# Causal mask for the row-max scores moved from a PE accumulation to a fused VectorE mask-and-reduce, with the LSTM gate scratch sharing a buffer

A Trainium2 kernel in raw Bass, reviewed for correctness before it was run.

## The reference

~~~python
import numpy as np
import jax
import jax.numpy as jnp
def _softmax(x, axis=-1):
    return jax.nn.softmax(x, axis=axis)
def _gelu(x):
    return jax.nn.gelu(x, approximate=True)
def _silu(x):
    return jax.nn.silu(x)
def _sigmoid(x):
    return jax.nn.sigmoid(x)
def _layernorm(x, axis=-1, eps=1e-05):
    m = jnp.mean(x, axis=axis, keepdims=True)
    v = jnp.var(x, axis=axis, keepdims=True)
    return (x - m) / jnp.sqrt(v + eps)
def _scatter_add(tgt, idx, src, axis=0):
    return tgt.at[idx].add(src)
def _segment_sum(src, seg, n):
    return jax.ops.segment_sum(src, seg, n)
kernel_name = 'mk_adaln_d1_jaxref_r8_4ab6e0'
def setup_inputs(seed: int=0):
    np.random.seed(seed)
    _w = jnp.asarray
    def _L0_attn_setup():
        import jax, jax.numpy as jnp
        import numpy as np
        D_MODEL = 128
        NUM_HEADS = 16
        D_K = D_MODEL // NUM_HEADS
        BATCH, SEQ = (2, 256)
        key = jax.random.key(seed)
        k = jax.random.split(key, 5)
        std = np.sqrt(2.0 / (D_MODEL + D_MODEL)).astype(np.float32)
        return {'x': jax.random.normal(k[0], (BATCH, SEQ, D_MODEL), dtype=jnp.float32), 'WQ': jax.random.normal(k[1], (D_MODEL, D_MODEL), dtype=jnp.float32) * std, 'WK': jax.random.normal(k[2], (D_MODEL, D_MODEL), dtype=jnp.float32) * std, 'WV': jax.random.normal(k[3], (D_MODEL, D_MODEL), dtype=jnp.float32) * std, 'WO': jax.random.normal(k[4], (D_MODEL, D_MODEL), dtype=jnp.float32) * std}
    _L0_attn_in = _L0_attn_setup()
    def _L0_ffn_setup():
        import jax, jax.numpy as jnp
        import numpy as np
        from jax import lax
        T, B, I, M, O = (32, 64, 128, 128, 128)
        def _xavier(key, shape):
            fan_out, fan_in = shape
            limit = float(np.sqrt(6.0 / (fan_in + fan_out)))
            return jax.random.uniform(key, shape, jnp.float32, -limit, limit)
        key = jax.random.key(seed)
        ks = jax.random.split(key, 9)
        x = jax.random.normal(ks[0], (T, B, I), jnp.float32)
        return {'x': x, 'wf': _xavier(ks[1], (M, I)), 'uf': _xavier(ks[2], (M, M)), 'bf': jnp.zeros((M,), jnp.float32), 'wi': _xavier(ks[3], (M, I)), 'ui': _xavier(ks[4], (M, M)), 'bi': jnp.zeros((M,), jnp.float32), 'wc': _xavier(ks[5], (M, I)), 'uc': _xavier(ks[6], (M, M)), 'bc': jnp.zeros((M,), jnp.float32), 'wo': _xavier(ks[7], (O, I)), 'uo': _xavier(ks[8], (O, M)), 'bo': jnp.zeros((O,), jnp.float32), 'in_c': jnp.zeros((M,), jnp.float32)}
    _L0_ffn_in = _L0_ffn_setup()
    _L0_c = _w((lambda *s: np.random.randn(*s).astype(np.float32) * 0.05)(4, 128))
    _L0_wmod = _w((lambda *s: np.random.randn(*s).astype(np.float32) * 0.05)(128, 6 * 128) * 128 ** (-0.5))
    _d = {'L0_attn_x': _L0_attn_in['x'], 'L0_attn_WQ': _L0_attn_in['WQ'], 'L0_attn_WK': _L0_attn_in['WK'], 'L0_attn_WV': _L0_attn_in['WV'], 'L0_attn_WO': _L0_attn_in['WO'], 'L0_ffn_wf': _L0_ffn_in['wf'], 'L0_ffn_uf': _L0_ffn_in['uf'], 'L0_ffn_bf': _L0_ffn_in['bf'], 'L0_ffn_wi': _L0_ffn_in['wi'], 'L0_ffn_ui': _L0_ffn_in['ui'], 'L0_ffn_bi': _L0_ffn_in['bi'], 'L0_ffn_wc': _L0_ffn_in['wc'], 'L0_ffn_uc': _L0_ffn_in['uc'], 'L0_ffn_bc': _L0_ffn_in['bc'], 'L0_ffn_wo': _L0_ffn_in['wo'], 'L0_ffn_uo': _L0_ffn_in['uo'], 'L0_ffn_bo': _L0_ffn_in['bo'], 'L0_ffn_in_c': _L0_ffn_in['in_c'], 'L0_c': _L0_c, 'L0_wmod': _L0_wmod}
    _x0 = _d['L0_attn_x']
    _d['L0_attn_x'] = jax.random.normal(jax.random.fold_in(jax.random.key(seed), 1), (4, 512, 128), dtype=_x0.dtype)
    del _x0
    return _d
def reference(L0_attn_x, L0_attn_WQ, L0_attn_WK, L0_attn_WV, L0_attn_WO, L0_ffn_wf, L0_ffn_uf, L0_ffn_bf, L0_ffn_wi, L0_ffn_ui, L0_ffn_bi, L0_ffn_wc, L0_ffn_uc, L0_ffn_bc, L0_ffn_wo, L0_ffn_uo, L0_ffn_bo, L0_ffn_in_c, L0_c, L0_wmod):
    def _L0_attn_ref(x, WQ, WK, WV, WO):
        import jax, jax.numpy as jnp
        import numpy as np
        D_MODEL = 128
        NUM_HEADS = 16
        D_K = D_MODEL // NUM_HEADS
        BATCH, SEQ = (2, 256)
        B, S, E = x.shape
        mask = jnp.where(jnp.triu(jnp.ones((S, S), dtype=bool), k=1), -jnp.inf, 0.0).astype(x.dtype)
        def heads(W):
            return (x @ W).reshape(B, S, NUM_HEADS, D_K).transpose(0, 2, 1, 3)
        Q, K, V = (heads(WQ), heads(WK), heads(WV))
        score = jnp.einsum('bhqd,bhkd->bhqk', Q, K) / jnp.sqrt(jnp.asarray(D_K, x.dtype))
        score = score + mask
        score = score - jnp.max(score, axis=-1, keepdims=True)
        score = jnp.exp(score)
        score = score / jnp.sum(score, axis=-1, keepdims=True)
        out = jnp.einsum('bhqk,bhkd->bhqd', score, V)
        out = out.transpose(0, 2, 1, 3).reshape(B, S, E)
        return out @ WO
    def _L0_ffn_ref(x, wf, uf, bf, wi, ui, bi, wc, uc, bc, wo, uo, bo, in_c):
        import jax, jax.numpy as jnp
        import numpy as np
        from jax import lax
        T, B, I, M, O = (32, 64, 128, 128, 128)
        def _xavier(key, shape):
            fan_out, fan_in = shape
            limit = float(np.sqrt(6.0 / (fan_in + fan_out)))
            return jax.random.uniform(key, shape, jnp.float32, -limit, limit)
        batch = x.shape[1]
        c0 = jnp.broadcast_to(in_c, (batch, in_c.shape[0]))
        def step(c, xt):
            ft = jax.nn.sigmoid(xt @ wf.T + c @ uf.T + bf)
            it = jax.nn.sigmoid(xt @ wi.T + c @ ui.T + bi)
            gt = jnp.tanh(xt @ wc.T + c @ uc.T + bc)
            c = ft * c + it * gt
            return (c, None)
        c_final, _ = lax.scan(step, c0, x)
        h = jnp.tanh(jnp.einsum('tbi,oi->tbo', x, wo) + c_final @ uo.T + bo)
        return h
    x = L0_attn_x
    mod = (_silu(L0_c) @ L0_wmod).reshape(L0_c.shape[0], 6, 1, -1)
    sa, ca, ga, sb, cb, gb = (mod[:, 0], mod[:, 1], mod[:, 2], mod[:, 3], mod[:, 4], mod[:, 5])
    ga = (2 * (ga >= 0) - 1) * jnp.maximum(jnp.abs(ga), 0.25)
    gb = (2 * (gb >= 0) - 1) * jnp.maximum(jnp.abs(gb), 0.25)
    h = _layernorm(x, axis=-1) * (1 + ca) + sa
    x = x + ga * _L0_attn_ref(h, L0_attn_WQ, L0_attn_WK, L0_attn_WV, L0_attn_WO)
    h = _layernorm(x, axis=-1) * (1 + cb) + sb
    x = x + gb * _L0_ffn_ref(h, L0_ffn_wf, L0_ffn_uf, L0_ffn_bf, L0_ffn_wi, L0_ffn_ui, L0_ffn_bi, L0_ffn_wc, L0_ffn_uc, L0_ffn_bc, L0_ffn_wo, L0_ffn_uo, L0_ffn_bo, L0_ffn_in_c)
    return x
_drawn_inputs = setup_inputs
def setup_inputs(seed=0):
    import zlib
    import numpy as np
    out = dict(_drawn_inputs(seed))
    spreads = {'L0_ffn_bf': (0.0, 2.0),
     'L0_ffn_bi': (0.0, 2.0),
     'L0_ffn_bc': (0.0, 0.792),
     'L0_ffn_bo': (0.0, 0.495),
     'L0_ffn_in_c': (0.0, 0.8)}
    factors = {'L0_ffn_wf': 3.248, 'L0_ffn_uf': 6.904, 'L0_ffn_ui': 4.824}
    for name, (base, spread) in spreads.items():
        noise = np.random.default_rng([zlib.crc32(name.encode()), seed]).standard_normal(out[name].shape)
        drawn = base * np.exp(spread * noise) if base else spread * noise
        out[name] = jnp.asarray(drawn.astype(out[name].dtype))
    for name, factor in factors.items():
        out[name] = (out[name] * factor).astype(out[name].dtype)
    return out
~~~

## The kernel before

This version passed the check below.

Parts that the change does not touch are left out, as marked.

~~~python
from contextlib import ExitStack
import concourse.bass as bass
from concourse import mybir
F32 = mybir.dt.float32
BF16 = mybir.dt.bfloat16
ALU = mybir.AluOpType
ACT = mybir.ActivationFunctionType
AX_X = mybir.AxisListType.X
P = 128
B, S, D = 4, 512, 128
H = 16
DK = D // H
NT = S // P
HG = 4
GB = H // HG
G = B * GB
NBANK = 10
SCALE = float(DK) ** -0.5
EPS = 1e-5
MASKED = -3.0e38
TWO_ONES = 1.001937866210938
Q_PART = (0, 0, 0, 1, 1, 2)
K_PART = (0, 1, 2, 0, 1, 0)
MAX_ROW = DK * len(Q_PART)
CW = 32
EXP_LAG, PV_LAG = 18, 30
def work_order():
    work = [(-58, "crow", 0), (-49, "silu", 0), (-48, "mod", 0), (-28, "wide", 0), (-24, "ga", 0), (-23, "floor", 0)]
    work += [(1, "bias", 0), (3, "w_in", 0), (6, "w_state", 0)]
    for b in range(B):
# ... lines 31 to 33 left out
        work += [(e + 4, "aggr1", b), (e + 17, "lnT1", b), (e + 20, "q", b), (e + 21, "mid_q", b), (e + 23, "k", b)]
        work += [(e + 24, "mid_k", b), (e + 25 if b < 2 else t - 22, "stack", b), (t - (29, 49, 13, 13)[b], "v", b)]
        work += [(t + 75 + i, "stat2", NT * b + i) for i in range(NT)] + [(t + 83 + i, "apply2", NT * b + i) for i in range(NT)]
        work += [(t + 71, "attnT", b), (t + 74, "wo", b), (t + 79, "aggr2", b)]
# ... lines 38 to 45 left out
WORK = work_order()
STEPS = range(WORK[0][0], WORK[-1][0] + 1)
SHARED = ("crow", "mod", "bias", "w_in", "w_state", "ga", "lnT1", "q", "k", "v", "maxT", "outT", "attnT", "wo", "lnT2",
          "gate_f", "gate_i", "gate_c")
LAST_SHARED = [("lnT2", B - 1), ("last_h", B - 1), ("last_y", B - 1)]
SHARED_AT = {w: n for n, w in enumerate([w[1:] for w in WORK if w[1] in SHARED] + LAST_SHARED)}
NORMS = [(w[1][-1], w[2]) for w in WORK if w[1] in ("aggr1", "aggr2")]
def work_at(t):
    return [w[1:] for w in WORK if w[0] == t]
def attention_at(t, lag):
    g, k = divmod(t - lag, NBANK)
    return (g, k) if 0 <= g < G else None
def exp_bank(k):
    pair, j = divmod(k, NBANK // 2)
    a, b = 2 * pair, 2 * pair + 1
    return ([(a, 0, 0, 512)], [(b, 0, 0, 512)], [(a, 1, 0, 384), (a, 3, 384, 128)],
            [(b, 1, 0, 384), (b, 3, 384, 128)], [(a, 2, 0, 256), (b, 2, 256, 256)])[j]
def max_bank(k):
    pair, j = divmod(k, NBANK // 2)
    a, b = 2 * pair, 2 * pair + 1
    return ([(a, 3, 0, 512)], [(b, 3, 0, 512)], [(a, 2, 0, 384), (a, 0, 384, 128)],
            [(b, 2, 0, 384), (b, 0, 384, 128)], [(a, 1, 0, 256), (b, 1, 256, 256)])[j]
def strip(h, j):
    return next((k, c0) for k in range(NBANK) for hh, jj, c0, _ in exp_bank(k) if (hh, jj) == (h, j))
def adaln_block(nc, x, WQ, WK, WV, WO, wf, uf, bf, wi, ui, bi, wc, uc, bc, wo, uo, bo, in_c, c, wmod, out):
    ctx = ExitStack()
    with ctx:
        def sb(name, shape, dt=F32):
            return ctx.enter_context(nc.sbuf_tensor(name, shape, dt))
        def sem(name):
            return ctx.enter_context(nc.semaphore(name))
        parts_dram = nc.dram_tensor("parts", [B, 2, 3, DK, H, S], BF16, kind="Internal")
        x_sb = sb("x_sb", [P, B, NT, D])
        x2_sb = sb("x2_sb", [P, B, NT, D])
        w_qkv = sb("w_qkv", [P, 3, D])
        wo_sb = sb("wo_sb", [P, D])
        wo_gated = sb("wo_gated", [P, B, D])
        ffn_w = sb("ffn_w", [P, 8, D])
        ffn_wT = sb("ffn_wT", [P, 8, D])
        wmod_sb = sb("wmod_sb", [P, 6 * D])
        c_rows = sb("c_rows", [B, D])
        c_cols = sb("c_cols", [P, B])
        bias_rows = sb("bias_rows", [5, D])
        bias_cols = sb("bias_cols", [P, 5])
        half_bias = sb("half_bias", [P, 2])
        silu_sb = sb("silu_sb", [P, 3, B])
        silu_wide = sb("silu_wide", [P, B, P])
        mod = sb("mod", [P, 6, B])
        gb_sb = sb("gb_sb", [P, 3, B])
        ga_sb = sb("ga_sb", [P, 3, B * D])
        ident = sb("ident", [P, P])
        ident_b = sb("ident_b", [P, P], BF16)
        mask2 = sb("mask2", [P, 2, P], BF16)
        m_half = sb("m_half", [P, NT])
        two_ones = sb("two_ones", [P, 1])
        stats = sb("stats", [P, 2, NT, 6])
        meanvar = sb("meanvar", [P, 2, NT, 2])
        rstd = sb("rstd", [P, 2, 2, NT])
        z_sb = sb("z_sb", [P, 2, NT, D])
        hT = sb("hT", [P, S])
        h2T = sb("h2T", [P, B, S])
        rem = sb("rem", [P, 2, S])
        parts = sb("parts_sb", [P, 2, 3, S], BF16)
        Qst = sb("Qst", [P, 2, H, S], BF16)
        Kst = sb("Kst", [P, 2, H, S], BF16)
        Vst = sb("Vst", [P, 2, NT, H, CW])
        negm = sb("negm", [P, 2, HG, NT])
        mrest = sb("mrest", [P, HG * NT])
        mparts = sb("mparts", [P, 2, 3, HG * NT], BF16)
        mrow = sb("mrow", [3 * HG * NT, 2, P], BF16)
        Pr = sb("Pr", [P, 2, NBANK, 512])
        oT = sb("oT", [P, 2, S])
        recip = sb("recip", [P, NT * HG])
        attn = sb("attn", [P, NT, D])
        attnT = sb("attnT", [P, S])
        gates = sb("gates", [P, 3, S])
        fc = sb("fc", [P, S])
        ig = sb("ig", [P, S])
        state2 = sb("state2", [P, S])
        h_out, hg = Pr[:, 0, 0:B], Pr[:, 0, B:2 * B]
        y_sb = Pr[:, 1, 0:B].rearrange("p b (i d) -> p b i d", i=NT)
        def bank(name):
            return ctx.enter_context(nc.psum_tensor(name, [P, 512], F32))
        ps_max = [bank(f"ps_max{n}") for n in range(3)]
        ps_exp = [bank(f"ps_exp{n}") for n in range(2)]
        ps_out = bank("ps_out")
        ps_shared = [bank(f"ps_shared{n}") for n in range(2)]
        ps_gate = ps_max
        ps_h = [ps_exp[0], ps_exp[1], ps_out, ps_shared[SHARED_AT["last_h", B - 1] % 2]]
        ps_y = [*ps_max, ps_shared[SHARED_AT["last_y", B - 1] % 2]]
        x_in = [sem(f"x_in{b}") for b in range(B)]
        c_in, bias_in, wmod_in, w_in, ffnw_in, wo_in = (sem(n) for n in ("c_in", "bias_in", "wmod_in", "w_in", "ffnw_in", "wo_in"))
        ident_made, consts_made, qst_clear, kst_set, v_ones = (sem(n) for n in ("ident_made", "consts_made", "qst_clear", "kst_set", "v_ones"))
        shared_filled = sem("shared_filled")
        shared_drained = [sem("shared_drained0"), sem("shared_drained1")]
        max_filled, max_drained = sem("max_filled"), sem("max_drained")
        exp_filled, exp_drained = sem("exp_filled"), sem("exp_drained")
        masked = sem("masked")
        out_filled, out_drained = sem("out_filled"), sem("out_drained")
        max_split, mrow_stored = sem("max_split"), [sem("mrow_in0"), sem("mrow_in1")]
        parts_hi, parts_mid, parts_lo = sem("parts_hi"), sem("parts_mid"), sem("parts_lo")
        parts_out = [[sem(f"parts_out_{o}{p}") for p in range(3)] for o in "qk"]
        stack_in = [sem("stack_in0"), sem("stack_in1")]
        first_heads_in = sem("first_heads_in")
        ln_tile, ln_stats, ln_rstd, ln_z = (sem(n) for n in ("ln_tile", "ln_stats", "ln_rstd", "ln_z"))
        silu_tanh, silu_ready, mod_ready = sem("silu_tanh"), sem("silu_ready"), sem("mod_ready")
        wo_ready, wide_ready = sem("wo_ready"), sem("wide_ready")
# ... lines 153 to 167 left out
        RUNS = [(0, 3), (3, 2), (5, 1)]
        def stacks_ready(eng, g):
            b = g // GB
            if g == 0:
                eng.wait_ge(first_heads_in, 16 * 6)
            else:
                eng.wait_ge(stack_in[b % 2], stacks_loaded(b))
        block = ctx.enter_context(nc.Block())
        @block.sync
        def _(sp):
            def store_part(b, part):
                for op in range(2):
                    sp.wait_ge((parts_hi, parts_mid, parts_lo)[part], 2 * b + op + 1)
                    sp.dma_start(parts_dram[b, op, part].rearrange("d h s -> h d s"), parts[:, op, part]).then_inc(parts_out[op][part], 16)
            def load_run(b, op, run, h0, h1, done):
                t, many = RUNS[run]
                rows, part = slice(DK * t, DK * (t + many)), run if op == 0 else many - 1
                sp.wait_ge(parts_out[op][part], 16 * (b + 1))
                if op == 0:
                    src = parts_dram[b, 0, run, :, h0:h1].rearrange("d h s -> d (h s)").unsqueeze(0).broadcast_to([many, DK, (h1 - h0) * S])
                else:
                    src = parts_dram[b, 1, 0:many, :, h0:h1].rearrange("t d h s -> (t d) (h s)")
                sp.dma_start((Qst, Kst)[op][rows, b % 2, h0:h1], src).then_inc(done, 16)
            def load_high_middle(b, h0, h1, done):
                for op, run in ((0, 0), (1, 2), (0, 1), (1, 1)):
                    load_run(b, op, run, h0, h1, done)
            def load_low(b, h0, h1, done):
                for op, run in ((0, 2), (1, 0)):
                    load_run(b, op, run, h0, h1, done)
            sp.dma_start(x_sb[:, 0], x[0].rearrange("(i p) d -> p i d", p=P)).then_inc(x_in[0], 16)
            for n, w in enumerate((WQ, WK, WV)):
                sp.dma_start(w_qkv[:, n], w[:, :]).then_inc(w_in, 16)
            sp.dma_start(x_sb[:, 1], x[1].rearrange("(i p) d -> p i d", p=P)).then_inc(x_in[1], 16)
            sp.dma_start(wo_sb[:], WO[:, :]).then_inc(wo_in, 16)
            for n, v in enumerate((bf, bi, bc, bo, in_c)):
                sp.dma_start(bias_rows[n:n + 1, :], v.rearrange("(a n) -> a n", a=1)).then_inc(bias_in, 16)
            for i, w in enumerate((wf, wi, wc, wo, uf, ui, uc, uo)):
                sp.dma_start(ffn_w[:, i], w[:, :]).then_inc(ffnw_in, 16)
            for t in STEPS:
                for kind, n in work_at(t):
                    if kind == "stack":
# ... lines 209 to 213 left out
                        if n < 2:
                            sp.wait_ge(qst_clear, n + 1)
                            sp.wait_ge(kst_set, n + 1)
                        else:
                            sp.wait_ge(exp_filled, NBANK * GB * (n - 1))
                            sp.dma_start(Qst[MAX_ROW:MAX_ROW + 3, n % 2], Qst[96:99, n % 2]).then_inc(stack_in[n % 2], 16)
                        first, done = (HG, first_heads_in) if n == 0 else (H, stack_in[n % 2])
                        load_high_middle(n, 0, first, done)
                        store_part(n, 2)
                        load_low(n, 0, first, done)
                        if n == 0:
                            load_high_middle(n, first, H, stack_in[0])
                            load_low(n, first, H, stack_in[0])
                    elif kind == "maxT":
                        wait_drained(sp, "maxT", n)
                        if n >= 2:
                            sp.wait_ge(mrow_stored[n % 2], 16 * (n // 2))
                        b, h = n // GB, HG * (n % GB)
                        sp.dma_start(Qst[MAX_ROW:MAX_ROW + 3, b % 2, h:h + HG, :], mrow[:, n % 2]).then_inc(mrow_stored[n % 2], 16)
            for b in range(B):
                sp.wait_ge(y_ready, b + 1)
                sp.dma_start(out[b].rearrange("(i p) d -> p i d", p=P), y_sb[:, b]).then_inc(y_out, 16)
            sp.wait_ge(y_out, 16 * B)
        @block.gpsimd
        def _(pool):
            steps = [0]
            def link(ins):
                steps[0] += 1
                ins.then_inc(pool_step, 1)
                pool.wait_ge(pool_step, steps[0])
            nc.gpsimd.memset(two_ones[:], TWO_ONES).then_inc(pair_made, 1)
            link(nc.gpsimd.memset(ident[:], 0.0))
            nc.gpsimd.affine_select(out=ident[:], in_=ident[:], compare_op=ALU.not_equal, fill=1.0, base=0,
                                    pattern=[[-1, P]], channel_multiplier=1).then_inc(ident_made, 1)
            nc.gpsimd.memset(Qst[:, 0].rearrange("p h s -> p (h s)").bitcast(F32), 0.0).then_inc(qst_clear, 1)
            nc.gpsimd.memset(m_half[:], -0.5).then_inc(small_made, 1)
            pool.wait_ge(small_made, 1)
            for t in STEPS:
                for kind, n in work_at(t):
                    if kind in ("aggr1", "aggr2"):
                        m = NORMS.index((kind[-1], n))
                        pool.wait_ge(ln_stats, m + 1)
                        link(nc.gpsimd.tensor_scalar(rstd[:, m % 2, 0], meanvar[:, m % 2, :, 1], EPS, None, ALU.add))
                        nc.gpsimd.tensor_tensor(out=rstd[:, m % 2, 1], in0=rstd[:, m % 2, 0], in1=m_half[:],
                                                op=ALU.pow).then_inc(ln_rstd, 1)
                        if (kind, n) == ("aggr1", 0):
                            link(nc.gpsimd.memset(mask2[:], 0.0))
                            nc.gpsimd.tensor_copy(ident_b[:], ident[:])
                            nc.gpsimd.affine_select(out=mask2[:], in_=mask2[:], compare_op=ALU.is_ge, fill=MASKED, base=0,
                                                    pattern=[[0, 2], [-1, P]], channel_multiplier=1).then_inc(consts_made, 1)
                            link(nc.gpsimd.memset(Vst[:], 0.0))
                            nc.gpsimd.memset(Vst[:, :, :, :, DK:DK + 1], 1.0).then_inc(v_ones, 1)
                            nc.gpsimd.memset(Qst[:, 1].rearrange("p h s -> p (h s)").bitcast(F32), 0.0).then_inc(qst_clear, 1)
                    elif kind in ("mid_q", "mid_k"):
                        op = "qk".index(kind[-1])
                        pool.wait_ge(parts_mid, 2 * n + op + 1)
                        nc.gpsimd.tensor_tensor(out=parts[:, op, 2], in0=rem[:, op], in1=parts[:, op, 1],
                                                op=ALU.subtract).then_inc(parts_lo, 1)
                    elif kind == "max_parts":
                        pool.wait_ge(max_drained, NBANK * (n + 1))
                        if n >= 2:
                            wait_filled(pool, "maxT", n - 2)
                        if n:
                            pool.wait_ge(max_split, n)
                        m, mp = negm[:, n % 2].rearrange("p h i -> p (h i)"), mparts[:, n % 2]
                        link(nc.gpsimd.tensor_copy(mp[:, 0], m))
                        link(nc.gpsimd.tensor_tensor(out=mrest[:], in0=m, in1=mp[:, 0], op=ALU.subtract))
                        link(nc.gpsimd.tensor_copy(mp[:, 1], mrest[:]))
                        nc.gpsimd.tensor_tensor(out=mp[:, 2], in0=mrest[:], in1=mp[:, 1], op=ALU.subtract).then_inc(max_split, 1)
                at = attention_at(t, EXP_LAG)
                if at and at[1] % 5 == 4:
                    g, k = at
                    pool.wait_ge(exp_drained, NBANK * g + k + 1)
                    first = Pr[:, g % 2, k - 4:k]
                    for blocks in (first[:, :, 0:P], first[:, 2:4, 384:512],
                                   Pr[:, g % 2, k].rearrange("p (h q) -> p h q", h=2)[:, :, 0:P]):
                        last = nc.gpsimd.affine_select(out=blocks, in_=blocks, compare_op=ALU.is_ge, fill=0.0, base=0,
                                                       pattern=[[0, blocks.shape[1]], [1, P]], channel_multiplier=-1)
                    last.then_inc(masked, 1)
        @block.scalar
        def _(act):
            def tanh_gate(out_, src, i):
                return nc.scalar.activation(out_, src, ACT.Tanh, scale=0.5 if i < 2 else 1.0,
                                            bias=half_bias[:, i:i + 1] if i < 2 else bias_cols[:, 2:3])
            act.dma_start(c_rows[:], c[:, :]).then_inc(c_in, 16)
            act.dma_start(wmod_sb[:], wmod[:, :]).then_inc(wmod_in, 16)
            nc.scalar.preload_act_table(ACT.Exp)
            def set_key_rows(b):
                act.wait_ge(pair_made, 1)
                nc.scalar.activation(Kst[:, b].rearrange("p h s -> p (h s)").bitcast(F32),
                                     two_ones[:, 0:1].broadcast_to([P, H * S // 2]), ACT.Copy).then_inc(kst_set, 1)
            for t in STEPS:
                for kind, n in work_at(t):
# ... lines 307 to 315 left out
                    if kind == "crow":
                        nc.scalar.activation(c_cols[:], src[:, 0:B], ACT.Copy).then_inc(done, 1)
                        wait_drained(act, kind, n)
                        nc.scalar.activation(silu_sb[:, 0], c_cols[:], ACT.Tanh, scale=0.5).then_inc(silu_tanh, 1)
                        set_key_rows(0)
                    elif kind == "bias":
                        nc.scalar.activation(bias_cols[:], src[:, 0:5], ACT.Copy).then_inc(done, 1)
                        wait_drained(act, kind, n)
                        nc.scalar.activation(half_bias[:], bias_cols[:, 0:2], ACT.Copy, scale=0.5).then_inc(act_step, 1)
                    elif kind == "w_in":
                        nc.scalar.activation(ffn_wT[:, 0:4].rearrange("p n m -> p (n m)"), src[:], ACT.Copy).then_inc(done, 1)
                    elif kind == "w_state":
                        nc.scalar.activation(ffn_wT[:, 4:8].rearrange("p n m -> p (n m)"), src[:], ACT.Copy, scale=0.5).then_inc(done, 1)
                    elif kind == "lnT1":
                        act.wait_ge(mod_ready, 1)
# ... lines 331 to 365 left out
                if at:
# ... lines 367 to 369 left out
                    act.wait_ge(exp_filled, NBANK * g + k + 1)
                    nc.scalar.activation(Pr[:, g % 2, k], ps_exp[(NBANK * g + k) % 2][:], ACT.Exp, scale=SCALE).then_inc(exp_drained, 1)
            n = B - 1
            wait_filled(act, "lnT2", n)
# ... lines 374 to 383 left out
        def _(dve):
            steps = [0]
            def link(ins):
                steps[0] += 1
                ins.then_inc(dve_step, 1)
# ... lines 389 to 394 left out
            def times_forget():
                nc.vector.scalar_tensor_tensor(out=fc[:], in0=gates[:, 0], scalar=1.0, in1=state2[:],
                                               op0=ALU.add, op1=ALU.mult).then_inc(forget_ready, 1)
            def new_state(n):
                link(nc.vector.scalar_tensor_tensor(out=ig[:], in0=gates[:, 1], scalar=1.0, in1=gates[:, 2], op0=ALU.add, op1=ALU.mult))
                dve.wait_ge(forget_ready, n + 1)
                nc.vector.scalar_tensor_tensor(out=state2[:], in0=fc[:], scalar=0.5, in1=ig[:], op0=ALU.mult,
                                               op1=ALU.add).then_inc(state_ready, 1)
            for t in STEPS:
                for kind, n in work_at(t):
# ... lines 405 to 407 left out
                    if kind == "silu":
                        dve.wait_ge(silu_tanh, 1)
                        link(nc.vector.scalar_tensor_tensor(out=silu_sb[:, 1], in0=silu_sb[:, 0], scalar=1.0, in1=c_cols[:],
                                                            op0=ALU.add, op1=ALU.mult))
                        nc.vector.tensor_scalar(silu_sb[:, 2], silu_sb[:, 1], 0.5, None, ALU.mult).then_inc(silu_ready, 1)
                    elif kind == "mod":
                        nc.vector.tensor_copy(mod[:].rearrange("p m b -> p (m b)"), src[:, 0:6 * B]).then_inc(done, 1)
                        wait_drained(dve, kind, n)
                        for m in (1, 4):
                            last = nc.vector.tensor_scalar(mod[:, m], mod[:, m], 1.0, None, ALU.add)
                        last.then_inc(mod_ready, 1)
                    elif kind == "wide":
# ... lines 420 to 423 left out
                        signed_floor(gb_sb[:, 2], mod[:, 5], gb_sb[:, 0], gb_sb[:, 1])
                        nc.vector.memset(state2[:], 0.0).then_inc(state_ready, 1)
                    elif kind == "bias":
                        dve.wait_ge(state_ready, 1)
                        wait_drained(dve, kind, n)
                        nc.vector.tensor_scalar(state2[:], state2[:], bias_cols[:, 4:5], 2.0, ALU.add, ALU.mult).then_inc(state_ready, 1)
                    elif kind == "ga":
                        nc.vector.tensor_copy(ga_sb[:, 0], src[:]).then_inc(done, 1)
                    elif kind == "floor":
                        wait_drained(dve, "ga", n)
# ... lines 434 to 438 left out
                    elif kind in ("stat1", "stat2"):
                        b, i = divmod(n, NT)
                        m = NORMS.index((kind[-1], b))
                        if i == 0 and kind == "stat1":
                            dve.wait_ge(x_in[b], 16)
                        if i == 0 and kind == "stat2":
                            wait_drained(dve, "wo", b)
                        if i == 0 and m >= 2:
                            dve.wait_ge(ln_rstd, m - 1)
                        src = x_sb if kind == "stat1" else x2_sb
                        nc.vector.bn_stats(stats[:, m % 2, i], src[:, b, i]).then_inc(ln_tile, 1)
                    elif kind in ("aggr1", "aggr2"):
                        m = NORMS.index((kind[-1], n))
                        dve.wait_ge(ln_tile, NT * (m + 1))
                        for i in range(NT):
                            last = nc.vector.bn_aggr(meanvar[:, m % 2, i], stats[:, m % 2, i])
                        last.then_inc(ln_stats, 1)
                    elif kind in ("apply1", "apply2"):
                        b, i = divmod(n, NT)
                        m = NORMS.index((kind[-1], b))
                        src = x_sb if kind == "apply1" else x2_sb
                        if i == 0:
                            dve.wait_ge(ln_rstd, m + 1)
                            if m >= 2:
                                wait_filled(dve, "lnT" + NORMS[m - 2][0], NORMS[m - 2][1])
                        nc.vector.tensor_scalar(z_sb[:, m % 2, i], src[:, b, i], meanvar[:, m % 2, i, 0:1],
                                                rstd[:, m % 2, 1, i:i + 1], ALU.subtract, ALU.mult).then_inc(ln_z, 1)
                    elif kind in ("q", "k"):
                        op = "qk".index(kind)
                        dve.wait_ge(parts_hi, 2 * n + op + 1)
                        if n:
                            dve.wait_ge(parts_lo, 2 * n)
                        nc.vector.tensor_tensor(out=rem[:, op], in0=shared_bank(kind, n)[:], in1=parts[:, op, 0],
                                                op=ALU.subtract).then_inc(drained_by(kind, n), 1)
                    elif kind in ("mid_q", "mid_k"):
                        op = "qk".index(kind[-1])
                        wait_drained(dve, kind[-1], n)
                        if n:
                            dve.wait_ge(parts_out[op][1], 16 * n)
                            dve.wait_ge(parts_out[op][2], 16 * n)
                        nc.vector.tensor_copy(parts[:, op, 1], rem[:, op]).then_inc(parts_mid, 1)
                    elif kind == "outT":
                        prod = src[:].rearrange("p (i c v) -> p i c v", i=NT, v=CW)
                        if n and n % GB == 0:
                            wait_filled(dve, "attnT", n // GB - 1)
                        if n:
                            wait_drained(dve, "outT", n - 1)
                        r = recip[:].rearrange("p (i c) -> p i c", i=NT)
                        link(nc.vector.reciprocal(r, prod[:, :, :, DK]))
                        h = HG * DK * (n % GB)
                        nc.vector.tensor_tensor(out=attn[:, :, h:h + HG * DK].rearrange("p i (c v) -> p i c v", v=DK),
                                                in0=prod[:, :, :, 0:DK], in1=r.unsqueeze(3).broadcast_to([P, NT, HG, DK]),
                                                op=ALU.mult).then_inc(done, 1)
                    elif kind == "wo":
                        nc.vector.tensor_tensor(out=x2_sb[:, n].rearrange("p i d -> p (i d)"), in0=src[:],
                                                in1=x_sb[:, n].rearrange("p i d -> p (i d)"), op=ALU.add).then_inc(done, 1)
                    elif kind == "forget":
                        dve.wait_ge(state_ready, n + 2)
                        wait_drained(dve, "gate_f", n)
                        times_forget()
                    elif kind == "state":
                        wait_drained(dve, "gate_i", n)
                        wait_drained(dve, "gate_c", n)
                        new_state(n)
                at = attention_at(t, 0)
                if at:
                    g, k = at
                    if k == 0 and g >= 2:
                        dve.wait_ge(max_split, g - 1)
                    dve.wait_ge(max_filled, NBANK * g + k + 1)
                    pb = ps_max[(NBANK * g + k) % 3]
                    m = negm[:, g % 2]
                    tiles = max_bank(k)
                    if tiles[0][3] == tiles[-1][3]:
                        h0, i = tiles[0][:2]
                        nc.vector.tensor_reduce(out=m[:, h0:h0 + len(tiles), i], in_=pb[:].rearrange("p (h k) -> p h k", h=len(tiles)),
                                                axis=AX_X, op=ALU.max, negate=True).then_inc(max_drained, 1)
                    else:
                        for h, i, c0, w in tiles:
                            last = nc.vector.tensor_reduce(out=m[:, h, i:i + 1], in_=pb[:, c0:c0 + w], axis=AX_X, op=ALU.max, negate=True)
                        last.then_inc(max_drained, 1)
            dve.wait_ge(state_ready, B + 1)
            dve.wait_ge(gate_ready, 1)
            times_forget()
            dve.wait_ge(gate_ready, 3)
            new_state(B - 1)
            for t in range(B + 1):
                if t < B:
                    dve.wait_ge(h_ready, t + 1)
                    nc.vector.tensor_scalar(hg[:, t], h_out[:, t], gb_sb[:, 2, t:t + 1], None, ALU.mult).then_inc(hg_ready, 1)
                if t:
                    dve.wait_ge(y_filled, t)
                    nc.vector.tensor_tensor(out=y_sb[:, t - 1].rearrange("p i d -> p (i d)"), in0=ps_y[t - 1][:],
                                            in1=x2_sb[:, t - 1].rearrange("p i d -> p (i d)"), op=ALU.add).then_inc(y_ready, 1)
        @block.tensor
        def _(pe):
            def fills(ins):
                ins.then_inc(shared_filled, 1)
            def take_shared(kind, n):
                at = SHARED_AT[kind, n]
                if at >= 2:
                    pe.wait_ge(shared_drained[at % 2], at // 2)
                return shared_bank(kind, n)
            def transpose_norm(which, n):
                m = NORMS.index((which, n))
                pb = take_shared("lnT" + which, n)
                for i in range(NT):
                    pe.wait_ge(ln_z, NT * m + i + 1)
                    last = nc.tensor.transpose(pb[:, P * i:P * (i + 1)], z_sb[:, m % 2, i], ident[:])
                fills(last)
            for t in STEPS:
                at = attention_at(t, 0)
                if at:
                    g, k = at
                    b, h0 = g // GB, HG * (g % GB)
                    if k == 0:
                        stacks_ready(pe, g)
                        pe.wait_ge(consts_made, 1)
                    n = NBANK * g + k
                    if n >= 3:
                        pe.wait_ge(max_drained, n - 2)
                    pb = ps_max[n % 3]
                    for first, (h, i, c0, w) in enumerate(max_bank(k)):
                        nc.tensor.matmul(pb[:, c0:c0 + w], Qst[:, b % 2, h0 + h, P * i:P * (i + 1)], Kst[:, b % 2, h0 + h, 0:w],
                                         start=first == 0, stop=False, skip_group_check=True)
                    if k % 5 < 2:
                        diag, rhs = pb[:, 384:512], mask2[:, 0]
                    elif k % 5 < 4:
                        diag, rhs = pb[:, 256:512], mask2[:].rearrange("p a k -> p (a k)")
                    else:
                        diag, rhs = pb[:].rearrange("p (a k) -> p a k", a=2)[:, :, P:2 * P], mask2[:]
                    nc.tensor.matmul(diag, ident_b[:], rhs, start=False, stop=True, skip_group_check=True).then_inc(max_filled, 1)
                for kind, n in work_at(t):
                    if kind not in SHARED:
                        continue
                    if kind in ("lnT1", "lnT2"):
                        transpose_norm(kind[-1], n)
                        continue
                    pb = take_shared(kind, n)
                    if kind == "crow":
                        pe.wait_ge(ident_made, 1)
                        pe.wait_ge(c_in, 16)
                        fills(nc.tensor.transpose(pb[:, 0:B], c_rows[:, :], ident[0:B, 0:B]))
                    elif kind == "bias":
                        pe.wait_ge(bias_in, 16 * 5)
                        fills(nc.tensor.transpose(pb[:, 0:5], bias_rows[:, :], ident[0:5, 0:5]))
                    elif kind in ("w_in", "w_state"):
                        pe.wait_ge(ffnw_in, 16 * 8)
                        for i in range(4):
                            last = nc.tensor.transpose(pb[:, P * i:P * (i + 1)], ffn_w[:, 4 * (kind == "w_state") + i], ident[:])
                        fills(last)
                    elif kind == "mod":
                        pe.wait_ge(silu_ready, 1)
                        pe.wait_ge(wmod_in, 16)
                        for m in range(6):
                            last = nc.tensor.matmul(pb[:, m * B:(m + 1) * B], wmod_sb[:, m * D:(m + 1) * D], silu_sb[:, 2], start=True, stop=True)
                        fills(last)
                    elif kind == "ga":
                        pe.wait_ge(wide_ready, 1)
                        for b in range(B):
                            last = nc.tensor.matmul(pb[:, b * D:(b + 1) * D], silu_wide[:, b], wmod_sb[:, 2 * D:3 * D], start=True, stop=True)
                        fills(last)
                    elif kind in ("q", "k"):
                        wait_drained(pe, "lnT1", n)
                        pe.wait_ge(w_in, 16 * 3)
                        fills(nc.tensor.matmul(pb[:], w_qkv[:, "qk".index(kind)], hT[:], start=True, stop=True))
                    elif kind == "v":
                        for i in range(NT):
                            last = nc.tensor.matmul(pb[:, P * i:P * (i + 1)], hT[:, P * i:P * (i + 1)], w_qkv[:, 2], start=True, stop=True)
                        fills(last)
                    elif kind == "maxT":
                        pe.wait_ge(max_split, n + 1)
                        fills(nc.tensor.transpose(pb[0:3 * HG * NT, 0:P // 2].bitcast(BF16),
                                                  mparts[:, n % 2].rearrange("p t m -> p (t m)"), ident_b[:]))
                    elif kind == "outT":
                        pe.wait_ge(out_drained, n + 1)
                        for i in range(NT):
                            last = nc.tensor.transpose(pb[:, P * i:P * (i + 1)], oT[:, n % 2, P * i:P * (i + 1)], ident[:])
                        fills(last)
                    elif kind == "attnT":
                        wait_drained(pe, "outT", GB * n + GB - 1)
                        for i in range(NT):
                            last = nc.tensor.transpose(pb[:, P * i:P * (i + 1)], attn[:, i], ident[:])
                        fills(last)
                    elif kind == "wo":
                        wait_drained(pe, "attnT", n)
                        pe.wait_ge(wo_ready, 1)
                        for i in range(NT):
                            last = nc.tensor.matmul(pb[:, P * i:P * (i + 1)], attnT[:, P * i:P * (i + 1)], wo_gated[:, n], start=True, stop=True)
                        fills(last)
                    else:
                        i = "fic".index(kind[-1])
                        pe.wait_ge(state_ready, n + 2)
# ... lines 632 to 651 left out
                if at and at[1] in (0, 2, 4, 6):
# ... lines 653 to 663 left out
                    if j == NT - 1:
                        last.then_inc(out_filled, 1)
            pe.wait_ge(max_drained, NBANK * G)
            pe.wait_ge(state_ready, B + 1)
            for i in range(3):
# ... lines 669 to 675 left out
            for i in range(3):
                nc.tensor.matmul(ps_gate[i][:], ffn_wT[:, i], h2T[:, B - 1], start=False, stop=True).then_inc(gate_filled, 1)
            take_shared("last_h", B - 1)
            nc.tensor.matmul(ps_h[B - 1][:], ffn_wT[:, 3], h2T[:, B - 1], start=True, stop=False)
            pe.wait_ge(state_ready, B + 2)
            for t in range(B):
                nc.tensor.matmul(ps_h[t][:], ffn_wT[:, 7], state2[:], start=False, stop=True).then_inc(h_filled, 1)
            for t in range(B):
                pe.wait_ge(hg_ready, t + 1)
# ... lines 685 to 687 left out
_INS = ["L0_attn_x", "L0_attn_WQ", "L0_attn_WK", "L0_attn_WV", "L0_attn_WO", "L0_ffn_wf", "L0_ffn_uf", "L0_ffn_bf",
        "L0_ffn_wi", "L0_ffn_ui", "L0_ffn_bi", "L0_ffn_wc", "L0_ffn_uc", "L0_ffn_bc", "L0_ffn_wo", "L0_ffn_uo",
        "L0_ffn_bo", "L0_ffn_in_c", "L0_c", "L0_wmod"]
def kernel(**inputs):
# ... lines 692 to 696 left out
    for name in _INS:
        a = np.ascontiguousarray(inputs[name])
        arrays[f"in_{name}"] = a
        args.append(nc.dram_tensor(f"in_{name}", a.shape, mybir.dt.from_np(a.dtype), kind="ExternalInput").ap())
    out = nc.dram_tensor("out", (B, S, D), F32, kind="ExternalOutput").ap()
# ... lines 702 to 705 left out
~~~

## The change

The row-max pass added the causal mask with an extra identity matmul into each score bank, then reduced the bank on VectorE. This version drops that matmul. VectorE adds a window of one wide mask, negates and reduces in a single `tensor_tensor_reduce` per tile, which relieves TensorE. `fc` and `ig` move into the finished `ga_sb` slots to make SBUF room for the wider mask and the discarded elementwise output.

~~~diff
--- before.py
+++ after.py
@@ -94,9 +94,10 @@
         gb_sb = sb("gb_sb", [P, 3, B])
         ga_sb = sb("ga_sb", [P, 3, B * D])
         ident = sb("ident", [P, P])
         ident_b = sb("ident_b", [P, P], BF16)
-        mask2 = sb("mask2", [P, 2, P], BF16)
+        mask = sb("mask", [P, S], BF16)
+        masked_scores = sb("masked_scores", [P, S], BF16)
         m_half = sb("m_half", [P, NT])
         two_ones = sb("two_ones", [P, 1])
         stats = sb("stats", [P, 2, NT, 6])
         meanvar = sb("meanvar", [P, 2, NT, 2])
@@ -118,11 +119,10 @@
         recip = sb("recip", [P, NT * HG])
         attn = sb("attn", [P, NT, D])
         attnT = sb("attnT", [P, S])
         gates = sb("gates", [P, 3, S])
-        fc = sb("fc", [P, S])
-        ig = sb("ig", [P, S])
         state2 = sb("state2", [P, S])
+        fc, ig = ga_sb[:, 1], ga_sb[:, 2]
         h_out, hg = Pr[:, 0, 0:B], Pr[:, 0, B:2 * B]
         y_sb = Pr[:, 1, 0:B].rearrange("p b (i d) -> p b i d", i=NT)
         def bank(name):
             return ctx.enter_context(nc.psum_tensor(name, [P, 512], F32))
@@ -256,12 +256,12 @@
                         link(nc.gpsimd.tensor_scalar(rstd[:, m % 2, 0], meanvar[:, m % 2, :, 1], EPS, None, ALU.add))
                         nc.gpsimd.tensor_tensor(out=rstd[:, m % 2, 1], in0=rstd[:, m % 2, 0], in1=m_half[:],
                                                 op=ALU.pow).then_inc(ln_rstd, 1)
                         if (kind, n) == ("aggr1", 0):
-                            link(nc.gpsimd.memset(mask2[:], 0.0))
+                            link(nc.gpsimd.memset(mask[:], 0.0))
                             nc.gpsimd.tensor_copy(ident_b[:], ident[:])
-                            nc.gpsimd.affine_select(out=mask2[:], in_=mask2[:], compare_op=ALU.is_ge, fill=MASKED, base=0,
-                                                    pattern=[[0, 2], [-1, P]], channel_multiplier=1).then_inc(consts_made, 1)
+                            nc.gpsimd.affine_select(out=mask[:], in_=mask[:], compare_op=ALU.is_ge, fill=MASKED, base=S - P,
+                                                    pattern=[[-1, S]], channel_multiplier=1).then_inc(consts_made, 1)
                             link(nc.gpsimd.memset(Vst[:], 0.0))
                             nc.gpsimd.memset(Vst[:, :, :, :, DK:DK + 1], 1.0).then_inc(v_ones, 1)
                             nc.gpsimd.memset(Qst[:, 1].rearrange("p h s -> p (h s)").bitcast(F32), 0.0).then_inc(qst_clear, 1)
                     elif kind in ("mid_q", "mid_k"):
@@ -502,22 +502,20 @@
                         new_state(n)
                 at = attention_at(t, 0)
                 if at:
                     g, k = at
+                    if k == 0 and g == 0:
+                        dve.wait_ge(consts_made, 1)
                     if k == 0 and g >= 2:
                         dve.wait_ge(max_split, g - 1)
                     dve.wait_ge(max_filled, NBANK * g + k + 1)
                     pb = ps_max[(NBANK * g + k) % 3]
                     m = negm[:, g % 2]
-                    tiles = max_bank(k)
-                    if tiles[0][3] == tiles[-1][3]:
-                        h0, i = tiles[0][:2]
-                        nc.vector.tensor_reduce(out=m[:, h0:h0 + len(tiles), i], in_=pb[:].rearrange("p (h k) -> p h k", h=len(tiles)),
-                                                axis=AX_X, op=ALU.max, negate=True).then_inc(max_drained, 1)
-                    else:
-                        for h, i, c0, w in tiles:
-                            last = nc.vector.tensor_reduce(out=m[:, h, i:i + 1], in_=pb[:, c0:c0 + w], axis=AX_X, op=ALU.max, negate=True)
-                        last.then_inc(max_drained, 1)
+                    for h, i, c0, w in max_bank(k):
+                        last = nc.vector.tensor_tensor_reduce(
+                            out=masked_scores[:, 0:w], in0=pb[:, c0:c0 + w], in1=mask[:, S - w:S], scale=-1.0, scalar=-MASKED,
+                            op0=ALU.add, op1=ALU.min, accum_out=m[:, h, i:i + 1])
+                    last.then_inc(max_drained, 1)
             dve.wait_ge(state_ready, B + 1)
             dve.wait_ge(gate_ready, 1)
             times_forget()
             dve.wait_ge(gate_ready, 3)
@@ -552,23 +550,16 @@
                     g, k = at
                     b, h0 = g // GB, HG * (g % GB)
                     if k == 0:
                         stacks_ready(pe, g)
-                        pe.wait_ge(consts_made, 1)
                     n = NBANK * g + k
                     if n >= 3:
                         pe.wait_ge(max_drained, n - 2)
                     pb = ps_max[n % 3]
-                    for first, (h, i, c0, w) in enumerate(max_bank(k)):
-                        nc.tensor.matmul(pb[:, c0:c0 + w], Qst[:, b % 2, h0 + h, P * i:P * (i + 1)], Kst[:, b % 2, h0 + h, 0:w],
-                                         start=first == 0, stop=False, skip_group_check=True)
-                    if k % 5 < 2:
-                        diag, rhs = pb[:, 384:512], mask2[:, 0]
-                    elif k % 5 < 4:
-                        diag, rhs = pb[:, 256:512], mask2[:].rearrange("p a k -> p (a k)")
-                    else:
-                        diag, rhs = pb[:].rearrange("p (a k) -> p a k", a=2)[:, :, P:2 * P], mask2[:]
-                    nc.tensor.matmul(diag, ident_b[:], rhs, start=False, stop=True, skip_group_check=True).then_inc(max_filled, 1)
+                    for h, i, c0, w in max_bank(k):
+                        last = nc.tensor.matmul(pb[:, c0:c0 + w], Qst[:, b % 2, h0 + h, P * i:P * (i + 1)], Kst[:, b % 2, h0 + h, 0:w],
+                                                start=True, stop=True)
+                    last.then_inc(max_filled, 1)
                 for kind, n in work_at(t):
                     if kind not in SHARED:
                         continue
                     if kind in ("lnT1", "lnT2"):
~~~

## The check

The check is the build for the chip, then a run in the instruction-level simulator with its race detector on. The run must end, and the outputs must be finite and agree with the reference within bounds. The ways it can end:

A. it passes
B. a data race: two accesses to the same memory (SBUF, PSUM or DRAM) that nothing orders, a PSUM bank conflict among them
C. a semaphore race: a wait that different increments can meet, or an increment or clear that is not ordered with a wait and can change what the wait sees
D. deadlock or hang: instructions wait on each other for ever, whether the build finds the cycle, the simulator stops, or the run times out
E. NaN or inf turns up in an output or on the way
F. wrong values: finite, but they differ from the reference by more than the check allows
G. a read of memory that was never written or still holds another tile's data, or an access out of bounds
H. the build refuses the kernel: no space, an operand or instruction that the hardware rules do not allow, or a check of the builder such as low-precision accumulation
I. the chip stops the program with an error

## The review, before the run

**Scratch output `masked_scores` (least trusted).** Every `tensor_tensor_reduce` writes `masked_scores[:, 0:w]`. For k=2 the two tiles write 384 and 128 columns back to back with no wait between them. Banks k=0 and k=1 are also unordered: PE fills bank 1 without waiting for bank 0's drain, so `max_filled` carries nothing back. These are write-after-write pairs on one engine.
- Nothing reads the buffer, and VectorE is a strict FIFO. The Trainium skill's VectorE page measures stale data only for same-engine read-after-write, and says the back end skips the semaphore for same-engine ordered edges.
- The old version already had unsynchronised overlapping PSUM writes on PE (scores, then `diag`) and passed.
- Against that, the author links `memset(Vst[:], 0.0)` before the ones, and waits for `outT` n-1 before rewriting `recip`. A detector that ignores program order on VectorE would report this pair first. No line closes the question.

**Mask geometry.** Pool keeps 0 where 384 + p - j >= 0. The window `mask[:, S - w:S]` maps column c to j = 512 - w + c, so c <= w - 128 + p is allowed. With w = 128(i+1) this is c <= 128i + p, the causal rule for query tile i. All four widths fit.

**Numerics.** The bf16 mask is about -3.004e38, finite. Score plus mask stays finite, and scale -1 gives about +3.004e38, which also fits the bf16 output. `op1=ALU.min` from 3e38 yields -max(score), the same sign and value as the old `negate=True`. Column 0 is always allowed, so each row has a real score. This assumes scale applies after `op0`. Rounding the maximum to bf16 would still cancel in the softmax.

**Operand rules.** There is one PSUM input (fp32) and one SBUF input (bf16). That mix is already used for `rem`. `accum_out` is an fp32 [P,1] slice. A builder restriction on this reduce form is a small risk.

**PSUM groups.** Each score matmul is now `start=True, stop=True`. In two-tile banks the second start clears written bits, not data, and nothing accumulates later. The `mod` and `v` fills use the same pattern.

**Semaphores.** There is still one `max_filled` and one `max_drained` increment per bank, from the last instruction, covering both tiles. PE's `max_drained, n - 2` still frees bank n-3. At the tail, `NBANK * G` still matches. `negm` reuse remains guarded by `max_split, g - 1`.

**Removed PE wait on `consts_made`.**
- VectorE waits for it at g=0, k=0 before reading `mask`; Pool increments it once, after the select.
- PE still reads `ident_b` in `maxT`, behind `max_split, n + 1`. Pool issues that increment after copying `ident_b`, having waited on `max_drained`, which follows VectorE's wait.
- No cycle: Pool's constants need only `ln_stats` 1, which VectorE produces before attention starts.

**`fc`/`ig` in `ga_sb[:, 1]` and `[:, 2]`.** Shapes match, as B*D = S = 512. The gate floor and output-weight gating run near step -23, mostly in omitted lines. The first `times_forget` waits for the drained `gate_f`. PE fills that gate after `wo` for batch 0, which waits on `wo_ready`, so the old reads are ordered if that increment ends the gating work. Later reuse keeps `forget_ready` and `state_ready`. `ga_sb[:, 0]` is untouched.

**Space.** Removing `fc` and `ig` frees 4096 bytes per partition; the wider mask and scratch add 1536. Total use falls.

**Uninitialised reads.** `mask` is fully written by memset and select, and `masked_scores` is never read.

The mathematics and cross-engine ordering close. The same-engine scratch overwrite is the remaining serious doubt; in-order writes make a pass slightly more likely.

Chances: A 0.47, B 0.36, C 0.01, D 0.02, E 0.01, F 0.04, G 0.01, H 0.07, I 0.01.

Forecast: A

## The result

The version failed with a data race.

~~~text
RaceCondition: Single-core race (core 0)
WRITE(masked_scores) without proper synchronization with prior op WRITE(masked_scores) which is DVE instruction #56, but this WRITE is only synchronized with DVE instructions through #54.
Prior Instruction I-1253 : DVE TENSOR_TENSOR_REDUCE_ADD_MIN wait:S[max_filled]>=1 out=[dt.bfloat16@masked_scores_set:[[512, 128], [1, 512]], dt.float32@negm_set+3:[[32, 128], [1, 1]]] in=[dt.float32@ps_max0_set:[[512, 128], [1, 512]], dt.bfloat16@mask_set:[[512, 128], [1, 512]], 300000000000000000000000000000000000000, -1] isa_opcode=174 verify=True op_name=TENSOR_TENSOR_REDUCE_ADD_MIN rd1_en=True subdim=0 shape=CustomDveShape.TTSS imm2=0.0 row=1 perf_max=0 stateful=False 
Current Instruction I-1258 : DVE TENSOR_TENSOR_REDUCE_ADD_MIN wait:S[max_filled]>=2 out=[dt.bfloat16@masked_scores_set:[[512, 128], [1, 512]], dt.float32@negm_set+7:[[32, 128], [1, 1]]] in=[dt.float32@ps_max1_set:[[512, 128], [1, 512]], dt.bfloat16@mask_set:[[512, 128], [1, 512]], 300000000000000000000000000000000000000, -1] isa_opcode=174 verify=True op_name=TENSOR_TENSOR_REDUCE_ADD_MIN rd1_en=True subdim=0 shape=CustomDveShape.TTSS imm2=0.0 row=1 perf_max=0 stateful=False 
~~~

## The repair

A later version passed the same check. Against the failing version:

~~~diff
--- before.py
+++ after.py
@@ -90,19 +90,18 @@
         half_bias = sb("half_bias", [P, 2])
         silu_sb = sb("silu_sb", [P, 3, B])
         silu_wide = sb("silu_wide", [P, B, P])
         mod = sb("mod", [P, 6, B])
         gb_sb = sb("gb_sb", [P, 3, B])
         ga_sb = sb("ga_sb", [P, 3, B * D])
         ident = sb("ident", [P, P])
         ident_b = sb("ident_b", [P, P], BF16)
         mask = sb("mask", [P, S], BF16)
-        masked_scores = sb("masked_scores", [P, S], BF16)
         m_half = sb("m_half", [P, NT])
         two_ones = sb("two_ones", [P, 1])
         stats = sb("stats", [P, 2, NT, 6])
         meanvar = sb("meanvar", [P, 2, NT, 2])
         rstd = sb("rstd", [P, 2, 2, NT])
         z_sb = sb("z_sb", [P, 2, NT, D])
         hT = sb("hT", [P, S])
         h2T = sb("h2T", [P, B, S])
         rem = sb("rem", [P, 2, S])
@@ -506,19 +505,19 @@
                     if k == 0 and g == 0:
                         dve.wait_ge(consts_made, 1)
                     if k == 0 and g >= 2:
                         dve.wait_ge(max_split, g - 1)
                     dve.wait_ge(max_filled, NBANK * g + k + 1)
                     pb = ps_max[(NBANK * g + k) % 3]
                     m = negm[:, g % 2]
                     for h, i, c0, w in max_bank(k):
                         last = nc.vector.tensor_tensor_reduce(
-                            out=masked_scores[:, 0:w], in0=pb[:, c0:c0 + w], in1=mask[:, S - w:S], scale=-1.0, scalar=-MASKED,
+                            out=pb[:, c0:c0 + w], in0=pb[:, c0:c0 + w], in1=mask[:, S - w:S], scale=-1.0, scalar=-MASKED,
                             op0=ALU.add, op1=ALU.min, accum_out=m[:, h, i:i + 1])
                     last.then_inc(max_drained, 1)
             dve.wait_ge(state_ready, B + 1)
             dve.wait_ge(gate_ready, 1)
             times_forget()
             dve.wait_ge(gate_ready, 3)
             new_state(B - 1)
             for t in range(B + 1):
                 if t < B:
~~~

## Which parts matter

Each of these was run through the same check:

- only the part of the repair at lines 515 to 515 (from `out=masked_scores[:, 0:w], in0=pb[:, c0:c0 + w], in1=mask[:, S - w:S],`) of the failing version: passed the check

## Why

**The fault.** The new reduce discards its elementwise result into one buffer shared by every tile: `out=masked_scores[:, 0:w]`. Every write starts at column 0, so any two of these instructions overlap, and no wait in this pass orders one after the previous.

**The two instructions in the message.** `negm` has shape `[P, 2, HG, NT]`, so offset 3 is h=0, i=3 and offset 7 is h=1, i=3. In `max_bank` these are `[(a, 3, 0, 512)]` and `[(b, 3, 0, 512)]` with a=0 and b=1. That makes them banks k=0 and k=1 of group g=0, which agrees with the inputs `ps_max0` and `ps_max1` and the waits `max_filled` >= 1 and >= 2. Both write all 512 columns of `masked_scores`.

**Why the wait orders nothing.** `max_filled` >= 2 says that PE filled bank 1. PE reaches that fill without hearing from VectorE about bank 0, because `if n >= 3: pe.wait_ge(max_drained, n - 2)` is skipped for n=1. The checker therefore finds the second write ordered only after VectorE instructions up to #54, while the first write is #56.

From n=3 on, PE's wait for `max_drained` n-2 means that bank n-3 is finished. `max_filled` for bank n thus vouches for the reduce of bank n-3, but not for those of n-2 and n-1. By that arithmetic the race would recur through the loop wherever no unrelated VectorE wait happens to fall between two reduces. It also occurs inside a two-tile bank, such as k=2, where widths 384 and 128 both start at column 0. Only the first pair was reported; the others are inferred, not run.

Program order on VectorE did not count for the checker here. It asks for a completion that the later instruction has waited for.

**The repair.** The line that matters is `out=pb[:, c0:c0 + w]`. Applied alone, at line 515, it passed the check. Each tile now overwrites the scores that it has just read, so the shared scratch is out of use.

- The two tiles of one bank have disjoint columns (for example 0–384 and 384–512).
- Neighbouring banks n, n+1 and n+2 are three different PSUM tensors.
- Bank n%3 is written again only after PE waited for `max_drained` n-2, refilled it and raised `max_filled`. The later write is ordered after the earlier one through PE.
- After the loop, PE waits for `max_drained, NBANK * G` before it reuses these banks as `ps_gate`.

The output is fp32 into PSUM, which meets the four-byte rule for VectorE writes. The next score matmul has `start=True`, so the masked values left in the bank are overwritten rather than accumulated.

This cures the race: the overlapping unordered accesses no longer exist. Deleting the `masked_scores` allocation is clean-up and had no part in the pass. The move of `fc` and `ig`, the mask window and the removed PE wait on `consts_made` stay in the passing version, so they were not the fault.

**Not settled.** Which instructions are #54 and #55 cannot be read from the message. A dedicated scratch with one row per `n % 3`, indexed by `c0`, should be ordered by the same argument; not run.

## On a chip

The raced bytes should do no harm to the outputs on a chip, because nothing reads `masked_scores` and its final contents do not matter in either order. This rests on the code: the change introduces the buffer and uses it only as an output. No chip run is shown.

## The review in hindsight

The review named the cause, down to banks k=0 and k=1 and the two tiles of k=2, but chose A over B. The step that tipped it was "in-order writes make a pass slightly more likely": it assumed that the detector accepts VectorE program order for a write after a write.

Two supports were weak. "Nothing reads the buffer" bears on values, not on whether two accesses are ordered. "The old version already had unsynchronised overlapping PSUM writes on PE" concerns accumulating matmuls on another engine and shows nothing about VectorE.

The code pointed the other way. In the visible VectorE lines, each overwrite of a reused buffer stands behind a wait that reaches back to its last use. `stats` waits on `ln_rstd`, `rem` on `parts_lo`, `parts[:, op, 1]` on `parts_out`, `recip` on the previous `outT`, and `negm` on `max_split`. `masked_scores` was the only visible buffer without one. Against the overwrite the review set two guards of this kind, the linked `Vst` memset on Pool and the `recip` wait on VectorE, and still wrote "No line closes the question", which by its own account left the suspicion open.

The checks of the mask window, signs, semaphore counts and aliasing of `fc` and `ig` were consistent with the passing repair.

## What to carry to other kernels

When an instruction gains an output that nobody wants, treat that output as a real write: find who wrote or read those bytes before and which wait orders each of them against it. Under this race detector, two VectorE instructions that overwrite the same SBUF bytes need a waited-for completion or an explicit drain between them, even if the data is never read. A semaphore from a producer that runs several buffers ahead vouches only for the consumer work it waited on, here three banks back. Putting the unwanted result in storage that already has a fill-and-drain handshake, such as the bank just read, can give the order without a new semaphore; check that the drain is signalled by the last such write and that nothing still reads or accumulates onto the old contents.
